# A change to a kernel

A Trainium2 kernel in raw Bass. Each change is traced through the code before it is run; then its result is given, and at the end why.

## The inputs

From the reference program:

~~~python
kernel_name = 'mk_flamingo_gated_d2_seqx_r4_70f2af'
~~~

The reference program's inputs, by name, type and shape:

~~~text
x: float32 [4, 512, 256]
ctx_1024: float32 [4, 64, 256]
mask_1x1xSxS2_ik0: int32 [1, 1, 512, 64]
g_xattn: float32 [2]
g_ffn: float32 [2]
L0_xattn_Wq: float32 [256, 256]
L0_xattn_Wk: float32 [256, 256]
L0_xattn_Wv: float32 [256, 256]
L0_xattn_Wo: float32 [256, 256]
L0_ffn_Wr: float32 [256, 8]
L0_ffn_br: float32 [8]
L0_ffn_W1: float32 [8, 256, 1024]
L0_ffn_b1: float32 [8, 1024]
L0_ffn_W2: float32 [8, 1024, 512]
L0_ffn_b2: float32 [8, 512]
L0_ffn_W3: float32 [8, 512, 256]
L0_ffn_b3: float32 [8, 256]
L1_xattn_Wq_w: float32 [256, 256]
L1_xattn_Wq_b: float32 [256]
L1_xattn_Wk_w: float32 [256, 256]
L1_xattn_Wk_b: float32 [256]
L1_xattn_Wv_w: float32 [256, 256]
L1_xattn_Wv_b: float32 [256]
L1_xattn_Wo_w: float32 [256, 256]
L1_xattn_Wo_b: float32 [256]
L1_ffn_gate_w: float32 [2, 256]
L1_ffn_w1: float32 [2, 256, 1024]
L1_ffn_b1: float32 [2, 1024]
L1_ffn_w2: float32 [2, 1024, 256]
L1_ffn_b2: float32 [2, 256]
L1_ffn_sw1: float32 [256, 1024]
L1_ffn_sb1: float32 [1024]
L1_ffn_sw2: float32 [1024, 256]
L1_ffn_sb2: float32 [256]
~~~

## The kernel

This version passes the check below. Parts that the changes do not touch are left out, as marked.

~~~python
import numpy as np
from contextlib import ExitStack
import concourse.bass as bass
from concourse import mybir
F32 = mybir.dt.float32
F32R = mybir.dt.float32r
BF16 = mybir.dt.bfloat16
I32 = mybir.dt.int32
ALU = mybir.AluOpType
ACT = mybir.ActivationFunctionType
AX = mybir.AxisListType
B, S, D = 4, 512, 256
KEYS = 64
HEADS = 16
HD = D // HEADS
P = 128
T = B * S
NT = T // P
TB = S // P
C = D // P
PAIRS = HEADS // 2
HPC = HEADS // C
E0, F1, F2 = 8, 1024, 512
E1, FH = 2, 1024
M1, M2, MH = F1 // P, F2 // P, FH // P
SLOT = 256
# ... lines 27 to 29 left out
EPS = 1e-5
# ... lines 31 to 37 left out
def f32(ap):
    return ap.bitcast(F32)
def mm3(nc, out, wh, wl, xh, xl, start, stop):
    nc.tensor.matmul(out, wh, xh, start=start, stop=False)
    nc.tensor.matmul(out, wh, xl, start=False, stop=False)
    return nc.tensor.matmul(out, wl, xh, start=False, stop=stop)
def normalise(nc, pool, mv, half, tmp, rstd, shift, step, count):
    def link(ins):
        nonlocal count
        count += 1
        ins.then_inc(step, 1)
        pool.wait_ge(step, count)
    link(nc.gpsimd.tensor_scalar(half, mv[:, :, 1], EPS, -0.5, ALU.add, ALU.mult))
    for _ in range(3):
        link(nc.gpsimd.tensor_tensor(tmp, rstd, rstd, ALU.mult))
        link(nc.gpsimd.tensor_tensor(tmp, tmp, half, ALU.mult))
        link(nc.gpsimd.tensor_scalar(tmp, tmp, 1.5, None, ALU.add))
# ... lines 55 to 72 stand in the diff
    link(nc.vector.tensor_tensor(eq, lg, top[:, :, None].to_broadcast([P, TB, E0]), ALU.is_ge))
    link(nc.vector.tensor_tensor(eq, eq, rank[:, None, :].to_broadcast([P, TB, E0]), ALU.mult))
    link(nc.vector.tensor_reduce(top, eq, AX.X, ALU.max))
    nc.vector.tensor_tensor(oh, eq, top[:, :, None].to_broadcast([P, TB, E0]), ALU.is_ge).then_inc(done, 1)
def rank_rows(nc, out, below, ones, oh, seen, base):
    nc.tensor.matmul(out, below, oh, start=True, stop=False)
    for i in range(1, TB):
        nc.tensor.matmul(out[:, i:TB], ones, oh[:, i - 1:i].to_broadcast([P, TB - i, E0]), start=False, stop=False)
    nc.tensor.matmul(out, ones, seen[:, None, :].to_broadcast([P, TB, E0]), start=False, stop=False)
    return nc.tensor.matmul(out, ones, base[:, None, :].to_broadcast([P, TB, E0]), start=False, stop=True)
# ... lines 83 to 86 left out
def sigmoid_attention(nc, k, io):
# ... lines 88 to 94 left out
    with ctx:
        def sb(name, shape, dt=F32):
            return ctx.enter_context(nc.sbuf_tensor(f"a_{name}", shape, dt))
        def sem(name):
            k["spent"].append(nc.alloc_semaphore(name=f"a_{name}"))
            return k["spent"][-1]
        w_raw, ctx_raw = k["w_raw"], k["ctx_raw"]
        w_hi, w_lo = sb("w_hi", [P, 4, C, D], F32R), sb("w_lo", [P, 4, C, D], F32R)
        kT = sb("kT", [P, C, B, KEYS])
        kz_hi, kz_lo = (sb(n, [P, C, B, PAIRS // C, 2, KEYS], F32R) for n in ("kz_hi", "kz_lo"))
        odd = sb("odd", [P, 2])
        vz = sb("vz", [P, B, PAIRS, 2 * HD])
        ln_st = sb("ln_st", [P, TB, 6])
# ... lines 108 to 114 stand in the diff
        rw = sb("rw", [P, C, E0])
        xrT = sb("xrT", [P, C, S])
        ctx_hi, ctx_lo = (sb(n, [P, C, B, 2, KEYS], F32R) for n in ("ctx_hi", "ctx_lo"))
        br = sb("br", [P, E0])
        prob = sb("prob", [P, PAIRS, S])
# ... lines 120 to 126 left out
        wh_ok, wl_ok, kp_done, kT_ok, odd_ok, kzh_ok, kzl_ok = (
            sem(n) for n in ("wh_ok", "wl_ok", "kp_done", "kT_ok", "odd_ok", "kzh_ok", "kzl_ok"))
        vp_done, vz_ok, vz0, kz0 = sem("vp_done"), sem("vz_ok"), sem("vz0"), sem("kz0")
        wk_ld, n0_ok, rp_ok = sem("wk_ld"), sem("n0_ok"), sem("rp_ok")
        bn_ok, mv_ok, rs_ok, ln_step = sem("bn_ok"), sem("mv_ok"), sem("rs_ok"), sem("ln_step")
        n1_ok, t1_done, th1_ok, tl1_ok = (sem(n) for n in ("n1_ok", "t1_done", "th1_ok", "tl1_ok"))
        n2_ok, t2_done, th2_ok = sem("n2_ok"), sem("t2_done"), sem("th2_ok")
        q_done, qh_ok, ql_ok = sem("q_done"), sem("qh_ok"), sem("ql_ok")
        s_done, p_ok, pv_done, oh_ok, ol_ok = (sem(n) for n in ("s_done", "p_ok", "pv_done", "oh_ok", "ol_ok"))
        y_done, y_used, lg_done, lg_ok = (sem(n) for n in ("y_done", "y_used", "lg_done", "lg_ok"))
# ... lines 137 to 142 left out
        ps = k["ps"]
        block = ctx.enter_context(nc.Block(no_gpsimd_drain=True))
        @block.sync
        def _(sp):
# ... lines 147 to 171 left out
        def _(pool):
            nc.gpsimd.memset(k["ident"][:], 0.0).then_inc(i_ok, 1)
            nc.gpsimd.memset(k["head_rows"][:], 1.0).then_inc(i_ok, 1)
# ... lines 175 to 178 left out
            nc.gpsimd.affine_select(out=k["head_rows"][:], in_=k["head_rows"][:], compare_op=ALU.is_ge, fill=0.0,
                                    base=0, pattern=[[-HD, HPC]], channel_multiplier=1).then_inc(i_ok, 1)
            pool.wait_ge(i_ok, 5)
            nc.gpsimd.affine_select(out=k["head_rows"][:], in_=k["head_rows"][:], compare_op=ALU.is_ge, fill=0.0,
                                    base=HD - 1, pattern=[[HD, HPC]], channel_multiplier=-1).then_inc(mk_ok, 1)
# ... lines 184 to 200 left out
            pool.wait_ge(rs_ok, 1)
            normalised(0, 0, xq, n0_ok, range(HALF, TB))
            nc.gpsimd.memset(vz[:], 0.0).then_inc(vz0, 1)
# ... lines 204 to 233 left out
        def _(act):
            def input_hi(b):
                act.wait_ge(t1_done, b + 1)
                nc.scalar.activation(k["xT_hi"][:, :, b * S:(b + 1) * S], ps[:, 0:2, :], ACT.Copy).then_inc(th1_ok, 1)
            def q_hi(b):
                act.wait_ge(q_done, b + 1)
                if b >= 2:
                    act.wait_ge(s_done, PAIRS * (b - 1))
                nc.scalar.activation(qT_hi[:, b % 2], ps[:, 2:4, :], ACT.Copy).then_inc(qh_ok, 1)
            def sigmoid(b, pairs):
                for j in pairs:
                    n = b * PAIRS + j
                    act.wait_ge(s_done, n + 1)
                    if b:
                        act.wait_ge(pv_done, C * (b - 1) + j // QUADS + 1)
                    nc.scalar.activation(prob[:, j], ps[:, 4 + n % 2, :], ACT.Sigmoid, scale=SCALE).then_inc(p_ok, 1)
            def output_hi(b, c):
                if b and c == 0:
                    act.wait_ge(y_done, TB * b)
                act.wait_ge(pv_done, C * b + c + 1)
                nc.scalar.activation(oT_hi[:, c], ps[:, 6 + c, :], ACT.Copy).then_inc(oh_ok, 1)
            act.wait_ge(i_ok, 5)
            flat = kz_hi[:].rearrange("p c b r a n -> p (c b r a n)").rearrange("p (a n) -> p a n", n=P)
            nc.scalar.activation(flat, k["ident"][:, None, :].to_broadcast([P, KZ // P, P]), ACT.Copy, scale=0.0).then_inc(kz0, 1)
            act.wait_ge(k["ctx_ld"], 16)
            nc.scalar.activation(ctx_hi[:], ctx_raw[:, :, :, None, :].to_broadcast([P, C, B, 2, KEYS]), ACT.Copy).then_inc(ctxh_ok, 1)
            act.wait_ge(wk_ld, 16)
            def weights_hi(w):
                nc.scalar.activation(w_hi[:, w], w_raw[:, w], ACT.Copy).then_inc(wh_ok, 1)
# ... lines 263 to 268 left out
            act.wait_ge(rs_ok, 1)
# ... lines 270 to 279 left out
            nc.scalar.activation(kT[:].rearrange("p c b n -> p c (b n)"), ps[:, 4:6, 0:B * KEYS], ACT.Copy).then_inc(kT_ok, 1)
# ... lines 281 to 283 left out
            def spread(j):
                for a in range(2):
                    r = slice(2 * HD * j, 2 * HD * (j + 1))
                    nc.scalar.activation(kz_hi[r, :, :, j, a, :].rearrange("p c b n -> p (c b) n"),
                                         kT[r].rearrange("p c b n -> p (c b) n"), ACT.Copy, scale=odd[r, a:a + 1]).then_inc(kzh_ok, 1)
# ... lines 289 to 293 left out
            for s in range(B + 1):
# ... lines 295 to 305 left out
                if s == B:
                    act.wait_ge(rs_ok, B + 1)
                    normalised(LAST, B - 1, k["xn"][:, (B - 1) * TB:, :], n2_ok)
                if s >= 1:
                    act.wait_ge(t2_done, s)
                    if s > 1:
                        act.wait_ge(lg_done, s - 1)
                    nc.scalar.activation(xrT[:], ps[:, 0:2, :], ACT.Copy).then_inc(th2_ok, 1)
# ... lines 314 to 318 left out
        def _(dve):
            def statistics(b, kind):
# ... lines 321 to 326 left out
                for i in range(TB):
                    last = nc.vector.bn_aggr(ln_mv[:, q, i, :], ln_st[:, i, :])
                last.then_inc(bn_ok, 1)
                dve.wait_ge(bn_ok, 3 * q + 2)
                nc.vector.tensor_scalar(ln_var[:], ln_mv[:, q, :, 1], EPS, None, ALU.add).then_inc(bn_ok, 1)
                dve.wait_ge(bn_ok, 3 * q + 3)
                nc.vector.tensor_scalar(ln_rstd[:, q].bitcast(I32), ln_var[:].bitcast(I32), -0.5, float(RSQRT_SEED),
# ... lines 334 to 340 stand in the diff
                statistics(b, 0)
            def input_lo(b):
                dve.wait_ge(th1_ok, b + 1)
                nc.vector.tensor_tensor(k["xT_lo"][:, :, b * S:(b + 1) * S], ps[:, 0:2, :],
                                        f32(k["xT_hi"][:, :, b * S:(b + 1) * S]), ALU.subtract).then_inc(tl1_ok, 1)
            def q_lo(b):
                dve.wait_ge(qh_ok, b + 1)
                nc.vector.tensor_tensor(qT_lo[:, b % 2], ps[:, 2:4, :], f32(qT_hi[:, b % 2]), ALU.subtract).then_inc(ql_ok, 1)
# ... lines 349 to 351 left out
            def residual(b):
                if b == 0:
                    dve.wait_ge(tg_ok, 1)
                for i in range(TB):
                    n = b * TB + i
                    dve.wait_ge(y_done, n + 1)
                    nc.vector.scalar_tensor_tensor(out=k["x"][:, n, :], in0=ps[:, 2 + n % 2, 0:D], scalar=k["tg"][:, 0:1],
                                                   in1=k["x"][:, n, :], op0=ALU.mult, op1=ALU.add).then_inc(y_used, 1)
                    dve.wait_ge(y_used, n + 1)
                    last = nc.vector.bn_stats(ln_st[:, i, :], k["x"][:, n, :])
                last.then_inc(bn_ok, 1)
            def logits(b):
                dve.wait_ge(lg_done, b + 1)
                lg = ps[:, 2, 0:TB * E0].rearrange("p (i e) -> p i e", e=E0)
                nc.vector.tensor_tensor(k["lg0"][:, b * TB:(b + 1) * TB, :], lg,
                                        br[:, None, :].to_broadcast([P, TB, E0]), ALU.add).then_inc(lg_ok, 1)
            links = [0]
            def link(ins):
                links[0] += 1
                ins.then_inc(r_link, 1)
                dve.wait_ge(r_link, links[0])
            def choose(b):
                if b == 0:
                    dve.wait_ge(r_ld, 2 * E0 + 2)
                dve.wait_ge(lg_ok, b + 1)
# ... lines 377 to 387 left out
            nc.vector.tensor_reduce(odd[:], k["head_rows"][:].rearrange("p (j a) -> p a j", a=2), AX.X, ALU.add).then_inc(odd_ok, 1)
# ... lines 389 to 397 left out
            def spread_lo(j):
                for a in range(2):
# ... lines 400 to 402 left out
                    nc.vector.scalar_tensor_tensor(out=lo, in0=kT[r].rearrange("p c b n -> p (c b) n"), scalar=odd[r, a:a + 1], in1=f32(hi),
                                                   op0=ALU.mult, op1=ALU.subtract).then_inc(kzl_ok, 1)
# ... lines 405 to 415 left out
            for b in range(B):
                dve.wait_ge(vp_done, C * (b % C + 1))
                src = ps[:, 6 + b % C, b // C * D:(b // C + 1) * D].rearrange("p (j a d) -> p j a d", a=2, d=HD)
# ... lines 419 to 421 left out
                last.then_inc(vz_ok, 1)
# ... lines 423 to 446 left out
        def _(pe):
            def input_T(b):
                if b:
                    pe.wait_ge(n1_ok, b)
                    pe.wait_ge(tl1_ok, b)
                else:
                    pe.wait_ge(n0_ok, 2)
                if b >= 3:
                    pe.wait_ge(th2_ok, b - 2)
                for c in range(C):
                    for i in range(TB):
                        last = nc.tensor.transpose(ps[:, c, i * P:(i + 1) * P], xq[:, i, c * P:(c + 1) * P], k["ident"][:])
                last.then_inc(t1_done, 1)
# ... lines 460 to 483 left out
            def rows_T(b):
# ... lines 485 to 492 left out
                last.then_inc(t2_done, 1)
            def logits(b):
                pe.wait_ge(th2_ok, b + 1)
                pe.wait_ge(c_ld, 32)
                pe.wait_ge(ql_ok, min(b + 3, B))
                pe.wait_ge(y_used, TB * (b + 1))
# ... lines 499 to 503 left out
            def scores(b, pairs):
                for j in pairs:
                    n = b * PAIRS + j
                    c, r = divmod(j, QUADS)
                    if n >= 2:
                        pe.wait_ge(p_ok, n - 1)
                    if n < QUADS:
                        pe.wait_ge(kzl_ok, 2 * r + 2)
                    hi, lo = (t[:, c, b, r].rearrange("p a n -> p (a n)") for t in (kz_hi, kz_lo))
                    mm3(nc, ps[:, 4 + n % 2, :], hi, lo, qT_hi[:, b % 2, c], qT_lo[:, b % 2, c], True, True).then_inc(s_done, 1)
            def weighted(b, c):
                pe.wait_ge(p_ok, b * PAIRS + (c + 1) * QUADS)
                if b == 0:
                    pe.wait_ge(vz_ok, B)
                if b:
                    pe.wait_ge(ol_ok, C * (b - 1) + c + 1)
                for j in range(QUADS):
                    last = nc.tensor.matmul(ps[2 * HD * j:2 * HD * (j + 1), 6 + c, :], vz[:, b, c * QUADS + j, :],
                                            prob[:, c * QUADS + j, :], start=True, stop=True)
                last.then_inc(pv_done, 1)
# ... lines 524 to 542 left out
            for b in (0, 2, 1, 3):
# ... lines 544 to 546 left out
                last.then_inc(vp_done, 1)
            pe.wait_ge(kT_ok, 1)
            pe.wait_ge(ql_ok, 1)
            for s in range(B + 1):
# ... lines 551 to 561 left out
                if 2 <= s < B:
                    pe.wait_ge(tl1_ok, min(s + 2, B))
# ... lines 564 to 573 left out
                if s < B:
                    pe.wait_ge(ql_ok, min(s + 2, B))
                    if s >= 1:
                        pe.wait_ge(lg_ok, s)
                    project(s)
                if s + 2 < B:
                    input_T(s + 2)
def softmax_attention(nc, k, io):
    NORMS = [(0, 0), (1, 0), (2, 0), (3, 0), (0, 1), (1, 1), (2, 1), (3, 1)]
    NTH = {n: i for i, n in enumerate(NORMS)}
    TICKS = NT + 2 * TB + 3
# ... lines 585 to 591 stand in the diff
            return ctx.enter_context(nc.sbuf_tensor(f"s_{name}", shape, dt))
        def sem(name):
            return ctx.enter_context(nc.semaphore(f"s_{name}"))
        kz_hi, kz_lo, vz, w_raw = k["kz_hi"], k["kz_lo"], k["vz"], k["w_raw"]
# ... lines 596 to 602 stand in the diff
        oT_hi, oT_lo = sb("oT_hi", [P, C, S], F32R), sb("oT_lo", [P, C, S], F32R)
        bq, bo = sb("bq", [P, C]), sb("bo", [P, D])
        bo_hi, bo_lo, ones_r = sb("bo_hi", [P, D], F32R), sb("bo_lo", [P, D], F32R), sb("ones_r", [P, P], F32R)
        rw, rw_hi, rw_lo = sb("rw", [P, C, E1]), sb("rw_hi", [P, C, E1], F32R), sb("rw_lo", [P, C, E1], F32R)
        mask_i, cap = sb("mask_i", [P, TB, KEYS], I32), sb("cap", [P, TB, KEYS])
        sc = sb("sc", [P, 3, HEADS, KEYS])
        top = sb("top", [P, 2, HEADS])
        pT = sb("pT", [P, PAIRS, S])
# ... lines 611 to 617 left out
        bn_ok, mv_ok, rs_ok, ln_step = sem("bn_ok"), sem("mv_ok"), sem("rs_ok"), sem("ln_step")
        n1_ok, t1_done, th1_ok, tl1_ok = (sem(n) for n in ("n1_ok", "t1_done", "th1_ok", "tl1_ok"))
        n2_ok, t2_done, th2_ok, tl2_ok = (sem(n) for n in ("n2_ok", "t2_done", "th2_ok", "tl2_ok"))
        q_done, qh_ok, ql_ok = sem("q_done"), sem("qh_ok"), sem("ql_ok")
        s_done, cl_ok, mx_ok, sub_ok, p_ok, den_ok, sum_ok, nm_ok = (
            sem(n) for n in ("s_done", "cl_ok", "mx_ok", "sub_ok", "p_ok", "den_ok", "sum_ok", "nm_ok"))
        pt_done, pc_ok, pv_done, oh_ok, ol_ok = (sem(n) for n in ("pt_done", "pc_ok", "pv_done", "oh_ok", "ol_ok"))
        y_done, y_used, lg_done, lg_ok = (sem(n) for n in ("y_done", "y_used", "lg_done", "lg_ok"))
        fb_ld, f1_ld, f2_ld = sem("fb_ld"), [sem(f"f1_ld{h}") for h in range(2)], [sem(f"f2_ld{h}") for h in range(2)]
        f1h_ok, f1l_ok, f2h_ok, f2l_ok = (sem(n) for n in ("f1h_ok", "f1l_ok", "f2h_ok", "f2l_ok"))
        u_hb, u_relu, u_hh, u_hl, u_y, u_used = (sem(n) for n in ("u_hb", "u_relu", "u_hh", "u_hl", "u_y", "u_used"))
        WQ, WO = range(2)
        ps = k["ps"]
        kb_ld, ctxh_ok, ctxl_ok, kwh_ok, kwl_ok, kp_done, kT_ok, kzh_ok, kzl_ok, vp_done, vz_ok = (
            sem(n) for n in ("kb_ld", "ctxh_ok", "ctxl_ok", "kwh_ok", "kwl_ok", "kp_done", "kT_ok", "kzh_ok", "kzl_ok",
                             "vp_done", "vz_ok"))
        kTh_ok, kTl_ok = sem("kTh_ok"), sem("kTl_ok")
        bk, bv = sb("bk", [P, C]), sb("bv", [P, D])
        ctx_hi, ctx_lo = (k[n][:, 0, T // 2:].rearrange("p (c b t n) -> p c b t n", c=C, b=B, t=2) for n in ("xT_hi", "xT_lo"))
        kw_hi, kw_lo = (k[n][:, 1, T // 2:].rearrange("p (w c d) -> p w c d", w=2, c=C) for n in ("xT_hi", "xT_lo"))
        plain = sc[:].rearrange("p a h n -> p (a h n)")
        kT, kT_hi, kT_lo = (plain[:, a * B * C * KEYS:(a + 1) * B * C * KEYS] for a in range(3))
        def of_head(t, h):
            return t[:, :, :, h * KEYS:(h + 1) * KEYS].rearrange("p b c n -> p (b c) n")
        def value_rows(b):
            return ps[:, 4 + b % 2, b // 2 * D:(b // 2 + 1) * D]
        def by_head(t):
            return t.rearrange("p (m n) -> p m n", n=KEYS)
        CLD = 16 * 3
        sw1_hi, sw1_lo, sw2_hi, sw2_lo = k["sw1_hi"], k["sw1_lo"], k["sw2_hi"], k["sw2_lo"]
        block = ctx.enter_context(nc.Block(no_gpsimd_drain=True))
        @block.sync
        def _(sp):
            sp.dma_start(bk[:], io["bk"]).then_inc(kb_ld, 16)
            sp.dma_start(bv[:], io["bv"]).then_inc(kb_ld, 16)
# ... lines 653 to 659 left out
            for h in range(2):
                sp.dma_start(f32(sw1_lo(h)), k["fw"][0, E1, :, h * FH:(h + 1) * FH]).then_inc(f1_ld[h], 16)
            sp.wait_ge(s_done, NT // 2)
            for h in range(2):
                sp.dma_start(f32(sw2_lo(h)), k["fw"][1, E1, :, h * FH:(h + 1) * FH]).then_inc(f2_ld[h], 16)
        @block.gpsimd
        def _(pool):
            def gather(b):
# ... lines 668 to 683 stand in the diff
                    nc.gpsimd.tensor_tensor(sc[:, n % 3], sc[:, n % 3], top[:, n % 2, :, None].to_broadcast([P, HEADS, KEYS]),
                                            ALU.subtract).then_inc(sub_ok, 1)
                if 1 <= n < NT + 1:
                    pool.wait_ge(sum_ok, n)
                    nc.gpsimd.tensor_tensor(sc[:, (n - 1) % 3], sc[:, (n - 1) % 3],
                                            rden[:, (n - 1) % 2, :, None].to_broadcast([P, HEADS, KEYS]), ALU.mult).then_inc(nm_ok, 1)
# ... lines 690 to 692 left out
                if n in W1_AT:
                    h = W1_AT.index(n)
                    pool.wait_ge(f1h_ok, h + 1)
                    nc.gpsimd.tensor_tensor(sw1_lo(h), f32(sw1_lo(h)), f32(sw1_hi(h)), ALU.subtract).then_inc(f1l_ok, 1)
# ... lines 697 to 700 left out
        def _(act):
            def norm(b, kind, out, done):
                q = NTH[b, kind]
                act.wait_ge(rs_ok, q + 1)
# ... lines 705 to 708 left out
            def norm_1(b):
                if b:
                    act.wait_ge(t1_done, b)
                norm(b, 0, xq, n1_ok)
            def transposed_hi(b, done, ok):
                act.wait_ge(done, b + 1)
                nc.scalar.activation(k["xT_hi"][:, :, b * S:(b + 1) * S], ps[:, 0:2, :], ACT.Copy).then_inc(ok, 1)
# ... lines 716 to 722 left out
            def hidden(u):
                for m in range(MH):
# ... lines 725 to 728 left out
                    nc.scalar.activation(u32[:, m % TB, :], ps[:, 6 + m % 2, 0:SLOT], ACT.Relu,
                                         bias=k["fb1"][:, E1 * MH + m:E1 * MH + m + 1]).then_inc(u_relu, 1)
            nc.scalar.activation(ctx_hi, k["ctx_raw"][:, :, :, None, :].to_broadcast([P, C, B, 2, KEYS]), ACT.Copy).then_inc(ctxh_ok, 1)
            act.wait_ge(k["wa_ld"], 32)
            for w in range(2):
                nc.scalar.activation(kw_hi[:, w], w_raw[:, w], ACT.Copy).then_inc(kwh_ok, 1)
            for w in range(2):
                nc.scalar.activation(w_hi[:, w], w_raw[:, 2 + w], ACT.Copy).then_inc(wh_ok, 1)
            act.wait_ge(kp_done, 1)
            act.wait_ge(kb_ld, 32)
            for m in range(C):
                last = nc.scalar.activation(kT.rearrange("p (b c n) -> p b c n", b=B, c=C)[:, :, m, :],
                                            ps[:, 2 + m, 0:B * KEYS].rearrange("p (b n) -> p b n", b=B), ACT.Identity, bias=bk[:, m:m + 1])
            last.then_inc(kT_ok, 1)
            act.wait_ge(kT_ok, 1)
            nc.scalar.activation(kT_hi.bitcast(F32R), kT, ACT.Copy).then_inc(kTh_ok, 1)
            act.wait_ge(kTh_ok, 1)
            for h in range(HPC):
# ... lines 747 to 755 stand in the diff
                if r == 1 and b + 1 < B:
                    q_hi(b + 1)
                if r == 3 and 0 <= b - 1 < B:
                    act.wait_ge(pv_done, b)
                    if b >= 2:
                        act.wait_ge(y_done, b - 1)
                    nc.scalar.activation(oT_hi[:], ps[:, 2:4, :], ACT.Copy).then_inc(oh_ok, 1)
# ... lines 763 to 768 stand in the diff
                        act.wait_ge(pv_done, (n - 2) // TB)
# ... lines 770 to 783 stand in the diff
                    transposed_hi(b + 2, t1_done, th1_ok)
                if n == NT:
                    act.wait_ge(s_done, NT)
                    for h in range(2):
                        act.wait_ge(f2_ld[h], 16)
                        nc.scalar.activation(sw2_hi(h), f32(sw2_lo(h)), ACT.Copy).then_inc(f2h_ok, 1)
# ... lines 790 to 792 left out
        def _(dve):
            def statistics(b, kind):
# ... lines 795 to 799 left out
                for i in range(TB):
                    last = nc.vector.bn_aggr(ln_mv[:, q, i, :], ln_st[:, i, :])
                last.then_inc(bn_ok, 1)
                dve.wait_ge(bn_ok, 3 * q + 2)
                nc.vector.tensor_scalar(ln_var[:], ln_mv[:, q, :, 1], EPS, None, ALU.add).then_inc(bn_ok, 1)
                dve.wait_ge(bn_ok, 3 * q + 3)
# ... lines 806 to 812 stand in the diff
                xb = k["x"][:, b * TB:(b + 1) * TB, :]
                nc.vector.scalar_tensor_tensor(out=xb, in0=k["xn"][:, b * TB:(b + 1) * TB, :], scalar=k["tg"][:, 2:3],
                                               in1=xb, op0=ALU.mult, op1=ALU.add).then_inc(xa_ok, 1)
                if b == 0:
                    dve.wait_ge(kTh_ok, 1)
                    nc.vector.tensor_tensor(kT_lo, kT, kT_hi, ALU.subtract).then_inc(kTl_ok, 1)
                dve.wait_ge(xa_ok, b + 1)
                statistics(b, 0)
            def transposed_lo(b, th, tl):
                dve.wait_ge(th, b + 1)
                nc.vector.tensor_tensor(k["xT_lo"][:, :, b * S:(b + 1) * S], ps[:, 0:2, :],
                                        f32(k["xT_hi"][:, :, b * S:(b + 1) * S]), ALU.subtract).then_inc(tl, 1)
            def q_lo(b):
# ... lines 826 to 829 left out
                last.then_inc(ql_ok, 1)
            def bounded(n):
# ... lines 832 to 840 left out
                nc.vector.tensor_reduce(top[:, n % 2], sc[:, n % 3], AX.X, ALU.max).then_inc(mx_ok, 1)
            def reciprocals(n):
# ... lines 843 to 845 left out
                nc.vector.tensor_reduce(den[:, n % 2], sc[:, n % 3], AX.X, ALU.add).then_inc(den_ok, 1)
                dve.wait_ge(den_ok, n + 1)
                nc.vector.reciprocal(rden[:, n % 2], den[:, n % 2]).then_inc(sum_ok, 1)
            def residual(b):
                dve.wait_ge(y_done, b + 1)
                xb = k["x"][:, b * TB:(b + 1) * TB, :]
                nc.vector.scalar_tensor_tensor(out=xb, in0=ps[:, 0:2, :].rearrange("p a (t d) -> p (a t) d", d=D), scalar=k["tg"][:, 1:2],
                                               in1=xb, op0=ALU.mult, op1=ALU.add).then_inc(y_used, 1)
                dve.wait_ge(y_used, b + 1)
# ... lines 855 to 861 stand in the diff
                for m in range(MH):
                    q = u * MH + m
                    dve.wait_ge(u_relu, q + 1)
# ... lines 865 to 874 left out
            nc.vector.tensor_tensor(ctx_lo.rearrange("p c b t n -> p (c b) t n"),
                                    k["ctx_raw"][:].rearrange("p c b n -> p (c b) n")[:, :, None, :].to_broadcast([P, C * B, 2, KEYS]),
                                    f32(ctx_hi.rearrange("p c b t n -> p (c b) t n")), ALU.subtract).then_inc(ctxl_ok, 1)
            for w in range(2):
                dve.wait_ge(kwh_ok, w + 1)
                nc.vector.tensor_tensor(kw_lo[:, w], w_raw[:, w], f32(kw_hi[:, w]), ALU.subtract).then_inc(kwl_ok, 1)
# ... lines 881 to 896 stand in the diff
            nc.vector.memset(cap[:, 0, :], 1.0).then_inc(cst_ok, 1)
            dve.wait_ge(cst_ok, 3)
            nc.vector.tensor_tensor(rw_lo[:], rw[:], f32(rw_hi[:]), ALU.subtract).then_inc(cst_ok, 1)
            nc.vector.tensor_tensor(bo_lo[:], bo[:], f32(bo_hi[:]), ALU.subtract).then_inc(cst_ok, 1)
            nc.vector.tensor_copy(ones_r[:].rearrange("p (a n) -> p a n", a=2), cap[:, 0:1, :].to_broadcast([P, 2, KEYS])).then_inc(cst_ok, 1)
            dve.wait_ge(cst_ok, 6)
# ... lines 903 to 912 stand in the diff
                if n < NT:
# ... lines 914 to 926 stand in the diff
                    if 0 <= b - 2 < B:
                        residual(b - 2)
# ... lines 929 to 931 left out
                if r == 3:
                    if b + 2 < B:
                        transposed_lo(b + 2, th1_ok, tl1_ok)
# ... lines 935 to 940 stand in the diff
                    add_shared(SECOND[n - 1])
        @block.tensor
        def _(pe):
            def input_T(b):
                pe.wait_ge(n1_ok, b + 1)
                if b:
                    pe.wait_ge(tl1_ok, b)
                for c in range(C):
                    for i in range(TB):
                        last = nc.tensor.transpose(ps[:, c, i * P:(i + 1) * P], xq[:, i, c * P:(c + 1) * P], k["ident"][:])
                last.then_inc(t1_done, 1)
            def q_proj(b):
                pe.wait_ge(tl1_ok, b + 1)
                pe.wait_ge(wl_ok, WQ + 1)
                if b:
                    pe.wait_ge(ql_ok, b)
                if b >= 3:
                    pe.wait_ge(ol_ok, b - 2)
                for m in range(C):
                    for c in range(C):
                        w = slice(m * P, (m + 1) * P)
                        last = mm3(nc, ps[:, 2 + m, :], w_hi[:, WQ, c, w], w_lo[:, WQ, c, w],
                                   k["xT_hi"][:, c, b * S:(b + 1) * S], k["xT_lo"][:, c, b * S:(b + 1) * S], c == 0, c == C - 1)
                last.then_inc(q_done, 1)
# ... lines 965 to 970 stand in the diff
                t = slice(i * P, (i + 1) * P)
                for c in range(C):
                    last = mm3(nc, ps[:, 6 + c, :], qT_hi[:, b % 2, c, t], qT_lo[:, b % 2, c, t],
                               kz_hi[:, b, c, :], kz_lo[:, b, c, :], True, True)
                last.then_inc(s_done, 1)
            def probs_T(n):
                if n == 0:
                    pe.wait_ge(vz_ok, B)
                pe.wait_ge(nm_ok, n + 1)
                if n:
                    pe.wait_ge(pc_ok, n)
                for j in range(PAIRS):
# ... lines 983 to 995 stand in the diff
                for i in range(TB):
                    o, t = ps[:, i // 2, (i % 2) * D:(i % 2 + 1) * D], slice(i * P, (i + 1) * P)
                    for c in range(C):
                        mm3(nc, o, oT_hi[:, c, t], oT_lo[:, c, t], w_hi[:, WO, c, :], w_lo[:, WO, c, :], c == 0, False)
# ... lines 1000 to 1002 left out
            def rows_T(b):
# ... lines 1004 to 1007 left out
                last.then_inc(t2_done, 1)
            def logits(b):
                pe.wait_ge(tl2_ok, b + 1)
# ... lines 1011 to 1017 stand in the diff
                pe.wait_ge(tl2_ok, u * SLOT // S + 1)
                pe.wait_ge(f1l_ok, 2)
                t = slice(u * SLOT, (u + 1) * SLOT)
                for m in range(MH):
# ... lines 1022 to 1026 left out
                    w = slice(m * P, (m + 1) * P)
# ... lines 1028 to 1031 left out
            def second_layer(u):
                pe.wait_ge(f2l_ok, 2)
                for t in range(HALVES):
                    if u:
                        pe.wait_ge(u_used, HALVES * (u - 1) + t + 1)
                    else:
                        pe.wait_ge(pc_ok, NT)
# ... lines 1039 to 1048 left out
            for m in range(C):
                for c in range(C):
                    w = slice(m * P, (m + 1) * P)
                    last = mm3(nc, ps[:, 2 + m, 0:B * KEYS], kw_hi[:, 0, c, w], kw_lo[:, 0, c, w],
# ... lines 1053 to 1055 left out
            for b in range(B):
                for c in range(C):
                    last = mm3(nc, value_rows(b), ctx_hi[:, c, b].rearrange("p t n -> p (t n)"),
                               ctx_lo[:, c, b].rearrange("p t n -> p (t n)"), kw_hi[:, 1, c, :], kw_lo[:, 1, c, :], c == 0, c == C - 1)
                last.then_inc(vp_done, 1)
# ... lines 1061 to 1078 stand in the diff
                        q_proj(b + 1)
                    if 0 <= b - 2 < B:
                        pe.wait_ge(tl1_ok, min(b + 2, B))
                        if b >= 3:
# ... lines 1083 to 1089 stand in the diff
                        pe.wait_ge(y_used, b - 1)
                    if b >= 3:
                        pe.wait_ge(lg_ok, b - 2)
                    input_T(b + 2)
                if r == 3 and 0 <= b - 2 < B:
                    pe.wait_ge(tl1_ok, min(b + 3, B))
                    pe.wait_ge(y_used, b - 1)
                    if b >= 3:
                        pe.wait_ge(lg_ok, b - 2)
# ... lines 1099 to 1107 left out
def routing_steps(nc, k, L, sb, sem):
# ... lines 1109 to 1122 left out
    step = sb("step", [P, T // SLOT])
# ... lines 1124 to 1132 left out
        sem(n) for n in ("r_chain", "consts", "oh_ok", "pre_ok", "pos_ok", "scat", "meta_ok"))
    if L:
        exp_step = sem("exp_step")
    ps = k["ps"]
    def on_pool(pool, meanwhile):
        for e in range(E):
            nc.gpsimd.memset(rank[:, e:e + 1], float(E - e)).then_inc(consts, 1)
        for j in range(T // SLOT):
            nc.gpsimd.memset(step[:, j:j + 1], float(j * SLOT)).then_inc(consts, 1)
# ... lines 1142 to 1158 left out
    def on_dve(dve, between=lambda step: None):
        chain = [0]
        def link(ins):
            chain[0] += 1
            ins.then_inc(chain_s, 1)
            dve.wait_ge(chain_s, chain[0])
# ... lines 1165 to 1171 left out
        if L:
            link(nc.vector.tensor_reduce(top[:], lg[:], AX.X, ALU.max))
            nc.vector.tensor_tensor(eq[:], lg[:], top[:, :, None].to_broadcast([P, NT, E]), ALU.subtract).then_inc(exp_step, 1)
# ... lines 1175 to 1189 left out
        link(nc.vector.scalar_tensor_tensor(out=word[:], in0=ends[:, 1:E + 1], scalar=float(1 << BITS), in1=ends[:, 0:E],
                                            op0=ALU.mult, op1=ALU.add))
        link(nc.vector.scalar_tensor_tensor(out=word[:], in0=seen[:, 0:E], scalar=float(1 << 2 * BITS), in1=word[:],
                                            op0=ALU.mult, op1=ALU.add))
# ... lines 1194 to 1217 left out
def experts_phase(nc, k, io):
    BL = M1 + M2
    ctx = ExitStack()
    with ctx:
        def sb(name, shape, dt=F32):
            return ctx.enter_context(nc.sbuf_tensor(f"e_{name}", shape, dt))
        def sem(name):
            return ctx.enter_context(nc.semaphore(f"e_{name}"))
# ... lines 1226 to 1248 left out
        gelu_ok, hh_ok, hl_ok, y_done, y_used = (sem(n) for n in ("gelu_ok", "hh_ok", "hl_ok", "y_done", "y_used"))
        ps, meta, xs, ys = k["ps"], k["meta0"], k["xs0"], k["ys0"]
        vz = k["vz"]
        LAST, UNITS = B - 1, T // SLOT
# ... lines 1253 to 1255 left out
        step, over = sb("r_step", [P, UNITS]), sb("r_over", [P, E0, UNITS])
        slots, some, ends, seen, ones, word = (sb(n, [P, w]) for n, w in (
            ("r_slots", E0), ("r_some", E0), ("r_ends", E0 + 1), ("r_prior", E0 + 1), ("r_ones", E0), ("r_word", E0)))
        spare, count = sb("r_spare", [P, E0]), sb("r_count", [P, SLOTS0 + 1])
# ... lines 1260 to 1262 left out
        after, gone = sb("r_after", [P, NT, E0]), sb("r_gone", [P, NT])
# ... lines 1264 to 1268 left out
        def _(sp):
# ... lines 1270 to 1289 left out
        def _(pool):
# ... lines 1291 to 1339 left out
        def _(act):
# ... lines 1341 to 1386 left out
        def _(dve):
# ... lines 1388 to 1418 left out
            def link(ins):
                nonlocal links
                links += 1
                ins.then_inc(r_link, 1)
                dve.wait_ge(r_link, links)
# ... lines 1424 to 1484 left out
        def _(pe):
# ... lines 1486 to 1535 left out
def last_ffn_phase(nc, k, io, out):
    FF = E1 + 1
    UNITS = T // SLOT
    PB = UNITS // B
    ctx = ExitStack()
    with ctx:
        def sb(name, shape, dt=F32):
            return ctx.enter_context(nc.sbuf_tensor(f"f_{name}", shape, dt))
        def sem(name):
            return ctx.enter_context(nc.semaphore(f"f_{name}"))
# ... lines 1546 to 1579 left out
        relu_ok, hh_ok, hl_ok, y_done, y_used = (sem(n) for n in ("relu_ok", "hh_ok", "hl_ok", "y_done", "y_used"))
        ps, meta, xs, ys = k["ps"], k["meta1"], k["xs1"], k["ys1"]
# ... lines 1582 to 1588 left out
        def _(sp):
# ... lines 1590 to 1600 left out
        def _(pool):
# ... lines 1602 to 1610 left out
            for e in range(E1):
                n0, n1, _ = slots_of(nc, pool, meta, e, SLOTS1)
# ... lines 1613 to 1627 left out
        def _(act):
# ... lines 1629 to 1648 left out
            for e in range(E1):
                n0, n1, _ = slots_of(nc, act, meta, e, SLOTS1)
# ... lines 1651 to 1658 left out
        def _(dve):
            chain = [0]
            def link(ins):
                chain[0] += 1
                ins.then_inc(chain_s, 1)
                dve.wait_ge(chain_s, chain[0])
# ... lines 1665 to 1712 left out
            for e in range(E1):
                n0, n1, _ = slots_of(nc, dve, meta, e, SLOTS1)
# ... lines 1715 to 1736 left out
        def _(pe):
# ... lines 1738 to 1777 left out
            for e in range(E1):
                n0, n1, _ = slots_of(nc, pe, meta, e, SLOTS1)
# ... lines 1780 to 1786 left out
def build(nc, io, out):
    ctx = ExitStack()
    with ctx:
        def sb(name, shape, dt=F32):
            return ctx.enter_context(nc.sbuf_tensor(name, shape, dt))
        k = {
            "ps": ctx.enter_context(nc.psum_tensor("psum", [P, 8, 512], F32)),
# ... lines 1794 to 1796 left out
            "head_rows": sb("head_rows", [P, HPC]),
# ... lines 1798 to 1819 left out
            k["xT_hi"], k["xT_lo"] = isb("xT_hi_0", [P, C, T], F32R), isb("xT_lo_0", [P, C, T], F32R)
            sigmoid_attention(nc, k, io)
        k["kz_hi"], k["kz_lo"] = (sb(n, [P, B, C, HPC * KEYS], F32R) for n in ("kz_hi", "kz_lo"))
        k["vz"] = sb("vz", [P, B, PAIRS, 2 * HD])
        experts_phase(nc, k, io)
        k["xT_hi"], k["xT_lo"] = sb("xT_hi_1", [P, C, T], F32R), sb("xT_lo_1", [P, C, T], F32R)
        k["fb1"] = sb("fb1", [P, (E1 + 1) * MH])
        sw1_hi, sw1_lo = sb("sw1_hi", [P, C, FH], F32R), sb("sw1_lo", [P, C, FH], F32R)
# ... lines 1828 to 1879 left out
~~~

## The check

Each version is built for the chip and then run in the instruction-level simulator with its race detector on. The run must end, and the outputs must be finite and agree with the reference within bounds. A version can fail by a data race, a semaphore race, a deadlock, NaN or inf, wrong values, a read of memory that it has not written, or a refusal by the build. The simulator fills memory that was never written with NaN and refuses most reads of bytes that still belong to an earlier tile.

## Change 1, to the kernel above

~~~diff
--- before.py
+++ after.py
@@ -55,18 +55,20 @@
         link(nc.gpsimd.tensor_tensor(rstd, tmp, rstd, ALU.mult))
     link(nc.gpsimd.tensor_tensor(shift, mv[:, :, 0], rstd, ALU.mult))
     return nc.gpsimd.tensor_scalar(shift, shift, -1.0, None, ALU.mult), count
-def normalise_on_vector(nc, dve, mv, half, tmp, rstd, shift, step, q):
-    count = 10 * q
+def normalise_on_vector(nc, dve, mv, var, tmp, rstd, shift, step, q):
+    count = 7 * q
     def link(ins):
         nonlocal count
         count += 1
         ins.then_inc(step, 1)
         dve.wait_ge(step, count)
-    link(nc.vector.tensor_scalar(half, mv[:, :, 1], EPS, -0.5, ALU.add, ALU.mult))
-    for _ in range(3):
-        link(nc.vector.tensor_tensor(tmp, rstd, rstd, ALU.mult))
-        link(nc.vector.tensor_tensor(tmp, tmp, half, ALU.mult))
-        link(nc.vector.scalar_tensor_tensor(out=rstd, in0=tmp, scalar=1.5, in1=rstd, op0=ALU.add, op1=ALU.mult))
+    link(nc.vector.tensor_tensor(tmp, rstd, rstd, ALU.mult))
+    link(nc.vector.tensor_tensor(tmp, tmp, var, ALU.mult))
+    link(nc.vector.scalar_tensor_tensor(out=tmp, in0=tmp, scalar=-10.0 / 3.0, in1=tmp, op0=ALU.add, op1=ALU.mult))
+    link(nc.vector.scalar_tensor_tensor(out=rstd, in0=tmp, scalar=5.0, in1=rstd, op0=ALU.add, op1=ALU.mult))
+    link(nc.vector.scalar_tensor_tensor(out=tmp, in0=rstd, scalar=-27.0 / 1024.0, in1=rstd, op0=ALU.mult, op1=ALU.mult))
+    link(nc.vector.tensor_tensor(tmp, tmp, var, ALU.mult))
+    link(nc.vector.scalar_tensor_tensor(out=rstd, in0=tmp, scalar=9.0 / 16.0, in1=rstd, op0=ALU.add, op1=ALU.mult))
     return nc.vector.scalar_tensor_tensor(out=shift, in0=mv[:, :, 0], scalar=-1.0, in1=rstd, op0=ALU.mult, op1=ALU.mult)
 def first_choice(nc, lg, top, eq, rank, oh, link, done):
     link(nc.vector.tensor_reduce(top, lg, AX.X, ALU.max))
@@ -108,7 +110,7 @@
         ln_mv = sb("ln_mv", [P, len(NORMS), TB, 2])
         ln_var, ln_half, ln_tmp = (sb(n, [P, TB]) for n in ("ln_var", "ln_half", "ln_tmp"))
         ln_rstd, ln_shift = sb("ln_rstd", [P, len(NORMS), TB]), sb("ln_shift", [P, len(NORMS), TB])
-        last_half, last_tmp, last_step = sb("last_half", [P, TB]), sb("last_tmp", [P, TB]), sem("last_step")
+        last_tmp, last_step = sb("last_tmp", [P, TB]), sem("last_step")
         xq = sb("xq", [P, TB, D])
         qT_hi, qT_lo = sb("qT_hi", [P, 2, C, S], F32R), sb("qT_lo", [P, 2, C, S], F32R)
         oT_hi, oT_lo = sb("oT_hi", [P, C, S], F32R), sb("oT_lo", [P, C, S], F32R)
@@ -334,7 +336,7 @@
                                         ALU.mult, ALU.add).then_inc(mv_ok, 1)
                 dve.wait_ge(mv_ok, q + 1)
                 if kind or not b:
-                    normalise_on_vector(nc, dve, ln_mv[:, q], last_half[:], last_tmp[:], ln_rstd[:, q], ln_shift[:, q], last_step,
+                    normalise_on_vector(nc, dve, ln_mv[:, q], ln_var[:], last_tmp[:], ln_rstd[:, q], ln_shift[:, q], last_step,
                                         b + kind).then_inc(rs_ok, 1)
             def norm_1(b):
                 dve.wait_ge(x_ld[b], 16)
@@ -585,7 +587,9 @@
     FIRST = {NT: 0, NT + 3: 1, NT + 6: 2}
     SECOND = {NT + 1: 0, NT + 5: 1, NT + 7: 2}
     assert len(FIRST) == DRAIN_UNITS
-    W1_AT = [6, 10]
+    W1_AT = [12, 15]
+    ROWS_AT = {NT - TB: 0, NT: 1, NT + 3: 2, NT + 2 * TB - 1: 3}
+    LOGITS = [0, 2, 2, 2]
     ctx = ExitStack()
     with ctx:
         def sb(name, shape, dt=F32):
@@ -596,7 +600,7 @@
         w_hi, w_lo = sb("w_hi", [P, 2, C, D], F32R), sb("w_lo", [P, 2, C, D], F32R)
         ln_st = sb("ln_st", [P, TB, 6])
         ln_mv = sb("ln_mv", [P, len(NORMS), TB, 2])
-        ln_var, ln_half, ln_tmp = (sb(n, [P, TB]) for n in ("ln_var", "ln_half", "ln_tmp"))
+        ln_var, ln_tmp = (sb(n, [P, TB]) for n in ("ln_var", "ln_tmp"))
         ln_rstd, ln_shift = sb("ln_rstd", [P, len(NORMS), TB]), sb("ln_shift", [P, len(NORMS), TB])
         xq = sb("xq", [P, TB, D])
         qT_hi, qT_lo = sb("qT_hi", [P, 2, C, S], F32R), sb("qT_lo", [P, 2, C, S], F32R)
@@ -668,16 +672,22 @@
                 for t in range(b * TB, (b + 1) * TB):
                     pool.indirect_dma_start(out=k["xn"][:, t, :], out_offset=None, in_=k["ys0"],
                                             in_offset=bass.IndirectOffsetOnAxis(ap=k["back0"][:, t:t + 1], axis=0)).then_inc(yg_ok[b], 16)
+            def spread(b):
+                for c in range(C):
+                    last = nc.gpsimd.tensor_tensor(kz_lo[:, b, c].rearrange("p (h n) -> p h n", n=KEYS),
+                                                   by_head(kT_lo)[:, b * C + c:b * C + c + 1, :].to_broadcast([P, HPC, KEYS]),
+                                                   k["head_rows"][:, :, None].to_broadcast([P, HPC, KEYS]), ALU.mult)
+                last.then_inc(kzl_ok, 1)
             nc.gpsimd.memset(bo[:], 0.0).then_inc(bo0, 1)
             gather(0)
             pool.wait_ge(yg_ok[0], 16 * TB)
             gather(1)
+            pool.wait_ge(kTl_ok, 1)
+            spread(0)
             pool.wait_ge(yg_ok[1], 16 * TB)
-            pool.wait_ge(kTl_ok, 1)
-            for h in range(HPC):
-                nc.gpsimd.tensor_tensor(of_head(kz_lo, h), by_head(kT_lo), k["head_rows"][:, h:h + 1, None].to_broadcast([P, B * C, KEYS]),
-                                        ALU.mult).then_inc(kzl_ok, 1)
             gather(2)
+            for b in range(1, B):
+                spread(b)
             for n in range(NT + 1):
                 if n < NT:
                     pool.wait_ge(mx_ok, n + 1)
@@ -747,9 +757,12 @@
                 nc.scalar.activation(of_head(kz_hi, h), by_head(kT_hi), ACT.Copy, scale=k["head_rows"][:, h:h + 1]).then_inc(kzh_ok, 1)
             norm_1(0)
             transposed_hi(0, t1_done, th1_ok)
+            norm_1(1)
+            for h in range(2):
+                act.wait_ge(f1_ld[h], 16)
+                nc.scalar.activation(sw1_hi(h), f32(sw1_lo(h)), ACT.Copy).then_inc(f1h_ok, 1)
             act.wait_ge(fb_ld, 32)
             q_hi(0)
-            norm_1(1)
             transposed_hi(1, t1_done, th1_ok)
             for n in range(TICKS):
                 b, r = divmod(n, TB)
@@ -763,6 +776,8 @@
                 if 1 <= n < NT + 1:
                     act.wait_ge(sub_ok, n)
                     nc.scalar.activation(sc[:, (n - 1) % 3], sc[:, (n - 1) % 3], ACT.Exp, scale=SCALE).then_inc(p_ok, 1)
+                if n in ROWS_AT:
+                    transposed_hi(ROWS_AT[n], t2_done, th2_ok)
                 if 2 <= n < NT + 2:
                     act.wait_ge(pt_done, n - 1)
                     if (n - 2) % TB == 0 and n > 2:
@@ -770,14 +785,8 @@
                     i = (n - 2) % TB
                     nc.scalar.activation(pT[:, :, i * P:(i + 1) * P], ps[:, 4:6, :].rearrange("p a (j q) -> p (a j) q", q=P),
                                          ACT.Copy).then_inc(pc_ok, 1)
-                if r == 0 and 0 <= b - 3 < B:
-                    transposed_hi(b - 3, t2_done, th2_ok)
                 if r == 1 and b + 2 < B:
                     norm_1(b + 2)
-                if n + 2 in W1_AT:
-                    h = W1_AT.index(n + 2)
-                    act.wait_ge(f1_ld[h], 16)
-                    nc.scalar.activation(sw1_hi(h), f32(sw1_lo(h)), ACT.Copy).then_inc(f1h_ok, 1)
                 if r == 2 and 0 <= b - 2 < B:
                     norm(b - 2, 1, k["xn"][:, (b - 2) * TB:(b - 1) * TB, :], n2_ok)
                 if r == 3 and b + 2 < B:
@@ -806,7 +815,7 @@
                 nc.vector.tensor_scalar(ln_rstd[:, q].bitcast(I32), ln_var[:].bitcast(I32), -0.5, float(RSQRT_SEED),
                                         ALU.mult, ALU.add).then_inc(mv_ok, 1)
                 dve.wait_ge(mv_ok, q + 1)
-                normalise_on_vector(nc, dve, ln_mv[:, q], ln_half[:], ln_tmp[:], ln_rstd[:, q], ln_shift[:, q], ln_step, q).then_inc(rs_ok, 1)
+                normalise_on_vector(nc, dve, ln_mv[:, q], ln_var[:], ln_tmp[:], ln_rstd[:, q], ln_shift[:, q], ln_step, q).then_inc(rs_ok, 1)
                 dve.wait_ge(rs_ok, q + 1)
             def norm_1(b):
                 dve.wait_ge(yg_ok[b], 16 * TB)
@@ -855,7 +864,7 @@
             def logits(b):
                 dve.wait_ge(lg_done, b + 1)
                 nc.vector.tensor_copy(k["lg1"][:, b * TB:(b + 1) * TB, :],
-                                      ps[:, 0, 0:TB * E1].rearrange("p (i e) -> p i e", e=E1)).then_inc(lg_ok, 1)
+                                      ps[:, LOGITS[b], 0:TB * E1].rearrange("p (i e) -> p i e", e=E1)).then_inc(lg_ok, 1)
             def hidden(u):
                 if u:
                     dve.wait_ge(u_y, HALVES * u)
@@ -881,16 +890,6 @@
             for w in range(2):
                 dve.wait_ge(wh_ok, w + 1)
                 nc.vector.tensor_tensor(w_lo[:, w], w_raw[:, 2 + w], f32(w_hi[:, w]), ALU.subtract).then_inc(wl_ok, 1)
-            norm_1(0)
-            dve.wait_ge(kb_ld, 32)
-            dve.wait_ge(vp_done, B)
-            for b in range(B):
-                src = value_rows(b).rearrange("p (j a d) -> p j a d", a=2, d=HD)
-                for a in range(2):
-                    r = slice(a * KEYS, (a + 1) * KEYS)
-                    last = nc.vector.tensor_tensor(vz[r, b, :, a * HD:(a + 1) * HD], src[r, :, a, :],
-                                                   bv[r, :].rearrange("p (j a d) -> p j a d", a=2, d=HD)[:, :, a, :], ALU.add)
-                last.then_inc(vz_ok, 1)
             dve.wait_ge(c_ld, CLD)
             nc.vector.tensor_copy(rw_hi[:], rw[:]).then_inc(cst_ok, 1)
             nc.vector.tensor_copy(bo_hi[:], bo[:]).then_inc(cst_ok, 1)
@@ -903,10 +902,22 @@
             nc.vector.tensor_scalar(cap[:], mask_i[:], 0.0, HUGE - MASKED, ALU.not_equal, ALU.mult).then_inc(cap_ok, 1)
             dve.wait_ge(cap_ok, 1)
             nc.vector.tensor_scalar(cap[:], cap[:], MASKED, None, ALU.add).then_inc(cap_ok, 1)
+            norm_1(0)
+            norm_1(1)
             transposed_lo(0, th1_ok, tl1_ok)
-            norm_1(1)
+            dve.wait_ge(kb_ld, 32)
+            dve.wait_ge(vp_done, B)
+            for b in range(B):
+                src = value_rows(b).rearrange("p (j a d) -> p j a d", a=2, d=HD)
+                for a in range(2):
+                    r = slice(a * KEYS, (a + 1) * KEYS)
+                    last = nc.vector.tensor_tensor(vz[r, b, :, a * HD:(a + 1) * HD], src[r, :, a, :],
+                                                   bv[r, :].rearrange("p (j a d) -> p j a d", a=2, d=HD)[:, :, a, :], ALU.add)
+                last.then_inc(vz_ok, 1)
             dve.wait_ge(fb_ld, 32)
             q_lo(0)
+            transposed_lo(1, th1_ok, tl1_ok)
+            norm_1(2)
             dve.wait_ge(cap_ok, 2)
             for n in range(TICKS):
                 b, r = divmod(n, TB)
@@ -914,13 +925,8 @@
                     bounded(n)
                 if 1 <= n < NT + 1:
                     reciprocals(n - 1)
-                if n == 0:
-                    transposed_lo(1, th1_ok, tl1_ok)
-                if r == 0:
-                    if 0 <= b - 3 < B:
-                        transposed_lo(b - 3, th2_ok, tl2_ok)
-                    if b + 2 < B:
-                        norm_1(b + 2)
+                if r == 0 and 1 <= b < B - 2:
+                    norm_1(b + 2)
                 if r == 1:
                     if b + 1 < B:
                         q_lo(b + 1)
@@ -935,6 +941,8 @@
                     if 0 <= b - 1 < B:
                         dve.wait_ge(oh_ok, b)
                         nc.vector.tensor_tensor(oT_lo[:], ps[:, 2:4, :], f32(oT_hi[:]), ALU.subtract).then_inc(ol_ok, 1)
+                if n in ROWS_AT:
+                    transposed_lo(ROWS_AT[n], th2_ok, tl2_ok)
                 if n in FIRST:
                     hidden(FIRST[n])
                 if n - 1 in SECOND:
@@ -965,6 +973,7 @@
             def scores(n):
                 b, i = divmod(n, TB)
                 if i == 0:
+                    pe.wait_ge(kzl_ok, b + 1)
                     pe.wait_ge(ql_ok, b + 1)
                 if n:
                     pe.wait_ge(cl_ok, n)
@@ -983,13 +992,15 @@
                     last = nc.tensor.transpose(ps[:, 4 + j // 4, (j % 4) * P:(j % 4 + 1) * P],
                                                sc[:, n % 3, 2 * j:2 * j + 2, :].rearrange("p h n -> p (h n)"), k["ident"][:])
                 last.then_inc(pt_done, 1)
-            def weighted(b):
-                pe.wait_ge(pc_ok, TB * (b + 1))
-                pe.wait_ge(ql_ok, min(b + 3, B))
-                for j in range(PAIRS):
+            def weighted(b, c):
+                if c == 0:
+                    pe.wait_ge(pc_ok, TB * (b + 1))
+                    pe.wait_ge(ql_ok, min(b + 3, B))
+                for j in range(c * PAIRS // C, (c + 1) * PAIRS // C):
                     r, c = 2 * HD * (j % 4), j // 4
                     last = nc.tensor.matmul(ps[r:r + 2 * HD, 2 + c, :], vz[:, b, j, :], pT[:, j, :], start=True, stop=True)
-                last.then_inc(pv_done, 1)
+                if c == C - 1:
+                    last.then_inc(pv_done, 1)
             def project(b):
                 pe.wait_ge(ol_ok, b + 1)
                 pe.wait_ge(wl_ok, WO + 1)
@@ -1011,7 +1022,7 @@
                 for i in range(TB):
                     t = slice(b * S + i * P, b * S + (i + 1) * P)
                     for c in range(C):
-                        last = mm3(nc, ps[:, 0, i * E1:(i + 1) * E1], k["xT_hi"][:, c, t], k["xT_lo"][:, c, t],
+                        last = mm3(nc, ps[:, LOGITS[b], i * E1:(i + 1) * E1], k["xT_hi"][:, c, t], k["xT_lo"][:, c, t],
                                    rw_hi[:, c, :], rw_lo[:, c, :], c == 0, c == C - 1)
                 last.then_inc(lg_done, 1)
             def first_layer(u):
@@ -1061,18 +1072,22 @@
             input_T(0)
             pe.wait_ge(kT_ok, 1)
             q_proj(0)
+            input_T(1)
             pe.wait_ge(cst_ok, 6)
             pe.wait_ge(kzh_ok, HPC)
-            pe.wait_ge(kzl_ok, HPC)
             scores(0)
-            input_T(1)
             for n in range(TICKS):
                 b, r = divmod(n, TB)
                 if r == 2 and 0 <= b - 1 < B:
-                    weighted(b - 1)
+                    if b == B:
+                        pe.wait_ge(lg_ok, b - 2)
+                    weighted(b - 1, 0)
+                    if n + 1 < NT:
+                        scores(n + 1)
+                    weighted(b - 1, 1)
                 if 2 <= n < NT + 2:
                     probs_T(n - 2)
-                if n + 1 < NT:
+                if n + 1 < NT and not (r == 2 and 0 <= b - 1 < B):
                     scores(n + 1)
                 if r == 0:
                     if b + 1 < B:
@@ -1083,7 +1098,8 @@
                             pe.wait_ge(tl2_ok, b - 2)
                         project(b - 2)
                 if r == 1 and 0 <= b - 3 < B:
-                    pe.wait_ge(y_used, min(b - 1, B))
+                    if b == 3:
+                        pe.wait_ge(y_used, b - 1)
                     logits(b - 3)
                 if r == 2 and b + 2 < B:
                     if b >= 2:
~~~

### Trace

1. Hunks in order.
   - `normalise_on_vector`: takes `var`, seven links per call, new polynomial.
   - Sigmoid phase: `last_half` is dropped and `ln_var` is passed.
   - Softmax tables: `W1_AT` becomes [12, 15]; `ROWS_AT` and `LOGITS` are new; `ln_half` is dropped.
   - Pool: `kz_lo` is built per batch by `spread(b)`; `kzl_ok` now ends at 4 instead of 8; `spread(1..3)` follow `gather(2)`.
   - ACT: `norm_1(1)` and the `sw1_hi` copies move ahead of `q_hi(0)`; the t2 copies follow `ROWS_AT`.
   - DVE: `logits` reads bank `LOGITS[b]`; the `vz` block moves after `transposed_lo(0)`; `transposed_lo(1)` and `norm_1(2)` move before the loop; the t2 subtractions follow `ROWS_AT`.
   - PE: `scores` waits `kzl_ok` at b+1; the wait on `kzl_ok` HPC is removed; `input_T(1)` moves before `scores(0)`; `weighted` is split in halves; logits bank and waits change.

2. Is the new polynomial right? Let y be the seed and z = y²·var. The lines give (z − 10/3)·z, then y' = y(z² − 10z/3 + 5), which is 8/3 of the third-order step y(15 − 10z + 3z²)/8. Next, −27/1024·(8/3)² = −3/16, so the factor is 9/16 − 3z'/16, where z' uses the scaled-down y. Times 8/3 this is 1.5 − 0.5z', exactly Newton. A seed error of about 3% leaves about 1e-4, then about 1e-8. `ln_var` already includes EPS. The values hold.

3. Do the counts hold? Seven `link` calls match `count = 7 * q`. In the sigmoid phase q is `b + kind`, giving 0 for (0,0) and 1..4 for kind 1. In the softmax phase q follows `NORMS`. The DVE calls `norm_1(0)`, `norm_1(1)`, `norm_1(2)`, then `norm_1(3)` at n=4 (`r == 0 and 1 <= b < B - 2` admits only b=1). The first `residual` needs b−2 ≥ 0, which is later. The order is kept. The last read of `ln_var` is link 6, waited on before any later statistics write it on the same engine.

4. Does the start order close a waiting cycle? Pool: `gather(0)`, `gather(1)`, then `kTl_ok`, which the DVE raises inside `norm_1(0)` after `yg_ok[0]` and `kTh_ok`. The DVE's `norm_1(1)` needs `yg_ok[1]`, issued before the Pool blocks. `norm_1(2)` needs `yg_ok[2]`, which follows `spread(0)`. PE `input_T(1)` needs `n1_ok` 2, and ACT's `norm_1(1)` needs `t1_done` 1 and the second DVE statistics; both precede the DVE's wait for `th1_ok`. It also needs `tl1_ok` 1, raised next. ACT then copies `sw1_hi` after `f1_ld`; the printed SP lines issue those loads before the `s_done` wait. No cycle appears.

5. Is the moved `vz` block safe in PSUM? It reads banks 4 and 5. `probs_T(0)`, the next printed writer there, waits `vz_ok` B. It closes there.

6. Does `spread(b)` write the bytes that `scores` reads? `kz_lo[:, b, c]` holds HPC·KEYS = 512 columns viewed as [8, 64]. The source row `b * C + c` of `by_head(kT_lo)` is one of eight rows of 64, broadcast over heads. `head_rows` is broadcast over keys. All operands are in SBUF, which suits GpSimd. `scores(n)` at i=0 waits `kzl_ok` b+1. The destination is covered.

7. How long must the source `kT_lo` survive? `plain = sc[:].rearrange(...)`, and `kT, kT_hi, kT_lo` are slices a·B·C·KEYS, with B·C·KEYS = 4·2·64 = 512. So `kT` is 0..511, `kT_hi` is 512..1023 and `kT_lo` is 1024..1535. `sc` is [P, 3, 16, 64], 1024 elements per slot. `kT` and `kT_hi` occupy slot 0; `kT_lo` is the first half of slot 1.

8. Can slot 1 be overwritten while `spread(1..3)` still read it? Before the change PE waited `kzl_ok` HPC ahead of `scores(0)`, so every Pool read of `kT_lo` finished before any score existed. Now `scores(0)` needs only `kzl_ok` 1, raised by `spread(0)`. Trace the next items:
   - PE `scores(0)` raises `s_done` to 1.
   - DVE `bounded(0)` handles the scores into slot 0; its ACT readers of `kT_hi` are covered by `kzh_ok` HPC.
   - PE at n=0 issues `scores(1)`: b=0, i=1, so no `kzl_ok` wait; it needs `cl_ok` 1.
   - DVE at n=1 runs `bounded(1)` on `sc[:, 1]`, the bytes of `kT_lo`.
   The first later wait on `kzl_ok` is at `scores(4)`, for value 2.

9. Does another edge from the Pool order it? The DVE's `norm_1(2)` waits `yg_ok[2]`, but `gather(2)` is issued before `spread(1)`, so its completion says nothing about `spread(1..3)`. `sub_ok` 1 comes after all the spreads, but the DVE at n=0 runs `bounded(0)` and, of the printed parts, neither `reciprocals` nor a norm. `bounded(1)` precedes `reciprocals(0)` at n=1. The clamp body of `bounded` is left out. Slot 1 and `top[:, 1]` have their first softmax use at n=1, so no reuse wait on Pool work is called for; the printed lines contain none.

10. Is the overlap real in time? `spread(1..3)` are six GpSimd two-input operations of 512 elements. The Trainium skill's GPSIMD page gives about 2.6 cycles per element for two inputs, so about 1.1 µs each and over 6 µs in all, starting while `gather(2)` is still moving. The DVE must finish `norm_1(2)` after that gather, with its statistics links, so in time the two may overlap or only nearly miss. No semaphore orders them either way, which is what a race detector tests. If the write wins, `kz_lo` for later batches takes scores in place of low parts, which would also disturb values.

11. `weighted` rebinds `c` inside its loop. For the call with 0, j runs 0..3 and c ends at 0; with 1, j runs 4..7 and c ends at 1. `pv_done` rises once, on the second call. The interleaved `scores(n + 1)` writes banks 6 and 7, while `weighted` writes 2 and 3.

12. Logits in bank 2: `logits(1)` at n=17 follows `project(2)` at n=16, which waits `ol_ok` 3, so `weighted(2)` has been read. `weighted(3, 0)` at n=18 waits `lg_ok` 2. `rows_T` ticks 11, 15, 19, 23 lie at or before `ROWS_AT` 12, 16, 19, 23, so the t2 copies have a producer. Some lines of the drain units are left out.

13. Weighing. Arithmetic, counts and start order hold. The fault is in steps 7 to 9: the DVE write to `sc[:, 1]` at n=1 against the Pool reads of `kT_lo` in `spread(1)` to `spread(3)`, with the removed `kzl_ok` HPC wait having been the only printed order. The one reservation is the unseen body of `bounded`. The forecast is a data race in SBUF, reported before any comparison of values.

Verdict before the run: it fails with a data race (chance of passing: 10 in 100).

### Result

The version failed with a data race.

~~~text
RaceCondition: Single-core race (core 0)
WRITE(s_sc) without proper synchronization with prior op READ(s_sc) which is Pool instruction #221, but this WRITE is only synchronized with Pool instructions through #216.
Prior Instruction I-2801 :  PL TensorTensor out=[dt.float32r@kz_lo_set+1024:[[4096, 128], [1, 512]]] in=[dt.float32@s_sc_set+1152:[[3072, 128], [0, 8], [1, 64]], dt.float32@head_rows_set:[[8, 128], [1, 8], [0, 64]]] op=AluOpType.mult 
Current Instruction I-3293 : DVE TensorScalarPtr wait:S[s_s_done]>=2 out=[dt.float32@s_sc_set+1024:[[3072, 128], [1, 1024]]] in=[dt.float32@psum_set+3072:[[4096, 128], [1, 1024]], -4000000000, dt.float32@s_cap_set+64:[[256, 128], [0, 16], [1, 64]]] op0=AluOpType.max reverse0=False op1=AluOpType.min reverse1=False apply_transpose=False is_tensor_scalar_addr=False is_scalar_tensor_tensor=True is_tensor_tensor_scan=False negate_second_output=False  update:S[s_cl_ok]++1
~~~

## Trying a fix

Steps 7 to 9 found it. DVE I-3293, `bounded(1)`, writes elements 1024 to 2047 of `s_sc`; Pool #221 reads 1152, row 2 of `kT_lo`, hence `spread(1)`. Ordering stops at #216. The first write of slot 1 must follow every `spread`; waiting there spares `scores(0)`.

~~~diff
--- before.py
+++ after.py
@@ -923,4 +923,6 @@
                 b, r = divmod(n, TB)
                 if n < NT:
+                    if n == 1:
+                        dve.wait_ge(kzl_ok, B)
                     bounded(n)
                 if 1 <= n < NT + 1:
~~~

`kzl_ok` reaches B only when `spread(3)` has ended, so the DVE write of slot 1 follows every Pool read of `kT_lo`. The spreads need `kTl_ok` and the gathers, none of which depends on `bounded(1)`, so no waiting cycle arises. Slot 2 lies outside the three staged arrays, so its first write needs no such wait. The remaining risk is a second fault in the moved drain work, partly left out; a pass is likely. Chance of passing: 86 in 100.

The patched version passed the check.

The pass confirms that the wait orders the DVE's first write of slot 1 after every `spread`; the patched version was not run on a chip. The patch cures the fault and keeps the split, but of the score work only `scores(0)`, `scores(1)` and `bounded(0)` may still run before `spread(3)` ends, because `scores(2)` waits for `cl_ok` 2, which `bounded(1)` raises. It gives up the overlap of `spread(1)` to `spread(3)` with `bounded(1)` and what follows it on the DVE. The same wait in PE before `scores(1)` would also do, holding those scores back too.

## Why change 1 failed

The deciding rule, from the message, is that a write must be synchronized with the earlier read. In the kernel before, `pe.wait_ge(kzl_ok, HPC)` stood ahead of `scores(0)`, so all eight Pool increments preceded any score. The Trainium skill's architecture page says that engines meet only through semaphores, so a chip could also store scores before the read and spoil `kz_lo`. How often is not run.

The trace in hindsight. The forecast was right. Steps 7 to 9 decided it, and they hold. The message settles the doubt over the left-out body of `bounded`: nothing in it orders the write after the later Pool reads. Step 10's timing remains an estimate, not run; step 2's seed error of about 3% rests on a left-out constant, `RSQRT_SEED`.

To carry over. When a wait for all of a producer's increments is removed, lowered or split into per-batch waits, list every buffer that the old wait also released, including slices aliased onto scratch, and find what now orders its first overwrite after the last read.
